# A change to a kernel

A Trainium2 kernel in Tile for eight cores. Each change is traced through the code before it is run; then its result is given, and at the end why.

## The inputs

From the reference program:

~~~python
kernel_name = 'mk_sandwich_d1_jaxref_r8_21e0ab'
~~~

The reference program's inputs, by name, type and shape, before any split over the cores:

~~~text
L0_attn_x: bfloat16 [4, 1024, 128]
L0_attn_Wq: bfloat16 [128, 128]
L0_attn_bq: bfloat16 [128]
L0_attn_Wk: bfloat16 [128, 128]
L0_attn_bk: bfloat16 [128]
L0_attn_Wv: bfloat16 [128, 128]
L0_attn_bv: bfloat16 [128]
L0_attn_Wo: bfloat16 [128, 128]
L0_attn_bo: bfloat16 [128]
L0_ffn_Wq: bfloat16 [128, 128]
L0_ffn_bq: bfloat16 [128]
L0_ffn_Wk: bfloat16 [128, 128]
L0_ffn_bk: bfloat16 [128]
L0_ffn_Wv: bfloat16 [128, 128]
L0_ffn_bv: bfloat16 [128]
L0_ffn_Wo: bfloat16 [128, 128]
L0_ffn_bo: bfloat16 [128]
L0_ffn_ln1_g: bfloat16 [128]
L0_ffn_ln1_b: bfloat16 [128]
L0_ffn_ln2_g: bfloat16 [128]
L0_ffn_ln2_b: bfloat16 [128]
L0_ffn_gate_w: bfloat16 [128, 8]
L0_ffn_gate_b: bfloat16 [8]
L0_ffn_W1: bfloat16 [8, 128, 512]
L0_ffn_b1: bfloat16 [8, 512]
L0_ffn_W2: bfloat16 [8, 512, 128]
L0_ffn_b2: bfloat16 [8, 128]
~~~

## The kernel

This version passes the check below. Parts that the changes do not touch are left out, as marked.

~~~python
import contextlib
import math
import ml_dtypes
import numpy as np
import concourse.bass as bass
from concourse import mybir
F32 = mybir.dt.float32
BF16 = mybir.dt.bfloat16
ALU = mybir.AluOpType
ACTF = mybir.ActivationFunctionType
ET = mybir.EngineType
I32 = mybir.dt.int32
GROUPS = [list(range(8))]
NB = 2
T = 1024
NQ = 256
KT = 8
H = 16
DH = 8
NE = 8
EPS = 1e-5
NEG = -1.0e30
SAFE = 75.0
EXCH = 4.0
SCALE = 1.0 / math.sqrt(DH)
def input_shard_spec():
    return {"L0_attn_x": ("core_a", None, None)}
# ... lines 28 to 75 left out
def kernel(tc, ins, outs):
# ... lines 77 to 79 left out
    A = lambda n: ins["L0_attn_" + n]
# ... lines 81 to 87 left out
    AX = mybir.AxisListType.X
    with contextlib.ExitStack() as es:
        cp = es.enter_context(tc.sbuf_pool(name="const", bufs=1))
        wp = es.enter_context(tc.sbuf_pool(name="work", bufs=2))
        sm = es.enter_context(tc.sbuf_pool(name="small", bufs=4))
        pp = es.enter_context(tc.sbuf_pool(name="probs", bufs=5))
        ps = es.enter_context(tc.psum_pool(name="ps", bufs=3))
        pa = es.enter_context(tc.psum_pool(name="pacc", bufs=1))
        pm = es.enter_context(tc.psum_pool(name="pmisc", bufs=1))
        es.enter_context(tc.manual_schedule())
        done = {("v", "a", 0, 3)}
        class Chain:
            def __init__(self, gen=None, keys=()):
                self.gen, self.keys, self.ct = gen, set(keys), 0.0
        class Clk:
            now = 0.0
            dve = 0.0
            cur = Chain()
            forced = False
        ck = Clk()
        side = []
        def spend(c, dve=False):
            ch = ck.cur
            t = max(ch.ct, ck.now)
            if dve:
                t = max(t, ck.dve)
                ck.dve = t + c
            ch.ct = t + c
        def run(ch):
            prev, ck.cur = ck.cur, ch
            try:
                next(ch.gen)
            except StopIteration:
                side.remove(ch)
            ck.cur = prev
        def step_side():
            for ch in list(side):
                while ch in side and ch.ct <= ck.now + 0.35:
                    run(ch)
        def drain_to(key):
            while key not in done:
                ch = next(c for c in side if key in c.keys)
                ck.forced = True
                run(ch)
                ck.forced = False
                if ck.cur.gen is None:
                    ck.now = max(ck.now, ch.ct)
        class Timed:
            def __init__(self, eng, cost, dve):
                self.eng, self.cost, self.dve = eng, cost, dve
            def __getattr__(self, name):
                fn = getattr(self.eng, name)
                if name in ("partition_id", "snap"):
                    return fn
                def call(*a, **k):
                    ap = k.get("in_", None) if "reduce" in name else k.get("out", None)
                    if ap is None:
                        ap = a[1] if "reduce" in name else a[0]
                    spend(self.cost(name, ap), self.dve)
                    return fn(*a, **k)
                return call
        def vcost(name, ap):
            if name == "bn_stats":
                return 0.21
            if name == "bn_aggr":
                return 0.08
            n = ap.free_size()
            return (66 + (n / 2 if n > 1024 else n)) / 960 + 0.03
        def gcost(name, ap):
            return 0.8 + 0.1 * ap.free_size() if ap.free_size() <= 16 else 0.5 + ap.free_size() * 0.002
        V_, GT = Timed(nc.vector, vcost, True), Timed(nc.gpsimd, gcost, False)
        G_, P_, A_ = nc.gpsimd, nc.tensor, nc.scalar
        def pe(c):
            spend(c + 0.3)
        def S(name="s"):
            return ps.tile([128, 1024], F32, tag="s", name=name)
        def M(name="m"):
            return pm.tile([128, 512], F32, tag="m", name=name)
        def Mb(name="mb"):
            return pm.tile([128, 1024], BF16, tag="m", name=name)
        def newacc():
            return pa.tile([128, 512], F32, tag="acc", name="acc")
        def accv(t):
            return t[:, 0:288].rearrange("p (q h c) -> p q h c", q=2, h=H)
        xt = [cp.tile([128, KT, 128], BF16, name=f"xt{b}") for b in range(NB)]
        def load_x(eng, b, hh):
            eng.dma_start(out=xt[b][:, 4 * hh : 4 * hh + 4, :],
                          in_=x[b, 512 * hh : 512 * hh + 512, :].rearrange("(k p) d -> p k d", p=128))
        warm = cp.tile([128, 8], F32, name="warm")
        zt = cp.tile([128, 512], BF16, name="zt")
        posr = cp.tile([128, T], BF16, name="posr")
        augK = cp.tile([128, 2, 8, 16], BF16, name="augK")
        augQ = cp.tile([128, 2, 8, 16], BF16, name="augQ")
        V_.memset(warm[:], 1.0)
        V_.memset(zt[:], 0.0)
        V_.memset(posr[:], 0.0)
        V_.memset(augK[:], 0.0)
        V_.memset(augQ[:], 0.0)
        brow = {l: cp.tile([1, 2, 8, 16], BF16, name="brow" + l) for l in "af"}
        for l in "af":
            V_.memset(brow[l][:], 0.0)
        A_.activation(out=warm[:, 0:1], in_=warm[:, 1:2], func=ACTF.Sqrt)
        hot = newacc()
        def heat(n):
            for _ in range(n):
                P_.matmul(hot[:, 0:512], lhsT=zt[:, 0:128], rhs=zt[:], start=True, stop=True)
        load_x(nc.sync, 0, 0)
        pid_s = nc.sync.partition_id()
        r_s = nc.sync.snap(pid_s % 4)
        perm = cp.tile([128, 160], BF16, name="perm")
        nc.sync.dma_start(out=perm[:], in_=perm_d[bass.ds(r_s, 1), :, :].rearrange("a p f -> (a p) f"))
        nc.sync.dma_start(out=posr[0:4, :], in_=pos_d[bass.ds(r_s, 1), :, :].rearrange("a p f -> (a p) f"))
        load_x(nc.sync, 0, 1)
        wr = {l + n: cp.tile([128, 128], BF16, name=l + n) for l in "af" for n in ("Wq", "Wk", "Wv", "Wo")}
        cb = cp.tile([128, 768], BF16, name="cb")
        cf = cp.tile([128, 20], F32, name="cf")
        A_.dma_start(out=wr["aWk"][:], in_=A("Wk")[:, :])
        A_.dma_start(out=wr["aWq"][:], in_=A("Wq")[:, :])
        A_.dma_start(out=cf[:], in_=cf_d[:, :])
        A_.dma_start(out=cb[:], in_=cb_d[:, :])
        G_.dma_start(out=augK[0:3, :, :, :].rearrange("p g h s -> p (g h s)"), in_=aug_d[:, :])
        G_.dma_start(out=augK[3:4, :, :, 0:8], in_=A("bk")[:].rearrange("(o g h d) -> o g h d", o=1, g=2, h=8))
        G_.dma_start(out=augQ[3:4, :, :, 0:8], in_=A("bq")[:].rearrange("(o g h d) -> o g h d", o=1, g=2, h=8))
        G_.dma_start(out=brow["a"][:, :, :, 0:8], in_=A("bk")[:].rearrange("(o g h d) -> o g h d", o=1, g=2, h=8))
        G_.dma_start(out=wr["aWv"][:], in_=A("Wv")[:, :])
        pid_v = V_.partition_id()
        g4_v = V_.snap((pid_v // 4) * 4)
        load_x(nc.sync, 1, 0)
        load_x(nc.sync, 1, 1)
        nc.sync.dma_start(out=wr["aWo"][:], in_=A("Wo")[:, :])
        rows = cp.tile([8, 128], BF16, name="rows")
        vecs = [A("bv"), Fi("bq"), Fi("bk"), Fi("bv")]
        for i, v in enumerate(vecs):
            nc.sync.dma_start(out=rows[i : i + 1, :], in_=v[:].unsqueeze(0))
        bcs = {}
        def load_bc(n, v):
            t = cp.tile([128, 128], BF16, name="bc" + n)
            nc.sync.dma_start(out=t[:], in_=v[:].unsqueeze(0).to_broadcast((128, 128)))
            bcs[n] = t
        nc.sync.dma_start(out=brow["f"][:, :, :, 0:8], in_=Fi("bk")[:].rearrange("(o g h d) -> o g h d", o=1, g=2, h=8))
        load_bc("abo", A("bo"))
        xo = [cp.tile([128, 2, 128], BF16, name=f"xo{b}") for b in range(NB)]
# ... lines 230 to 238 left out
        gb = cp.tile([128, NE], BF16, name="gb")
        nc.sync.dma_start(out=gb[:], in_=Fi("gate_b")[:].unsqueeze(0).to_broadcast((128, NE)))
        gw = cp.tile([128, NE], BF16, name="gw")
        nc.sync.dma_start(out=gw[:], in_=Fi("gate_w")[:, :])
        b2 = cp.tile([NE, 128], BF16, name="b2")
        nc.sync.dma_start(out=b2[:], in_=Fi("b2")[:, :])
        b1r = cp.tile([32, 128], BF16, name="b1r")
        nc.sync.dma_start(out=b1r[:], in_=Fi("b1")[:, :].rearrange("e (f p) -> (e f) p", p=128))
        w1 = cp.tile([128, NE, 512], BF16, name="w1")
        nc.sync.dma_start(out=w1[:], in_=Fi("W1")[:, :, :].rearrange("e d f -> d e f"))
        w2 = cp.tile([128, NE, 4, 128], BF16, name="w2")
# ... lines 250 to 252 left out
        wpad = {l + n: cp.tile([128, 2, 8, 16], BF16, name=f"{l}{n}p") for l in "af" for n in ("Wq", "Wk")}
        maskf = cp.tile([128, 8, NQ], BF16, name="maskf")
        mhalf = cp.tile([128, 8], F32, name="mhalf")
        ebase = cp.tile([128, 16], F32, name="ebase")
        Mexp = cp.tile([128, 2, 8, 16], BF16, name="Mexp")
        V = [[cp.tile([128, KT, H, 9], BF16, name=f"V{l}{b}") for b in range(NB)] for l in range(2)]
        Pd = {k: cp.tile([128, H, 128], BF16, name=f"Pd{k}") for k in (1, 2, 3)}
        for n in ("aWk", "aWq"):
            V_.memset(wpad[n][:], 0.0)
        G_.memset(V[0][0][:, :, :, 8:9], 1.0)
        G_.memset(mhalf[:], -0.5)
        G_.memset(ebase[:], math.e)
        quart = cp.tile([128, 2], F32, name="quart")
        G_.memset(quart[:], 0.25)
        ones = cp.tile([128, 1], BF16, name="ones")
        G_.memset(ones[:], 1.0)
        def pad_w(n):
            V_.tensor_copy(wpad[n][:, :, :, 0:8], wr[n][:].rearrange("p (g h d) -> p g h d", g=2, h=8))
        def stats(src, n):
            st = sm.tile([128, 8, 6], F32, tag="st", name="st")
            mv = sm.tile([128, 8, 2], F32, tag="mv", name="mv")
            for i in range(n):
                V_.bn_stats(out=st[:, i, :], in_=src(i))
            for i in range(n):
                V_.bn_aggr(out=mv[:, i, :], in_=st[:, i, :])
            return mv
        def rstd(mv, n, act=False):
            ve = sm.tile([128, 8], F32, tag="ve", name="ve")
            V_.tensor_scalar(out=ve[:, 0:n], in0=mv[:, 0:n, 1], scalar1=EPS, scalar2=None, op0=ALU.add)
            rs = sm.tile([128, 8], F32, tag="rs", name="rs")
            if act:
                sd = sm.tile([128, 8], F32, tag="sd", name="sd")
                A_.activation(out=sd[:, 0:n], in_=ve[:, 0:n], func=ACTF.Sqrt)
                V_.reciprocal(rs[:, 0:n], sd[:, 0:n])
            else:
                GT.tensor_tensor(out=rs[:, 0:n], in0=ve[:, 0:n], in1=mhalf[:, 0:n], op=ALU.pow)
            return rs
        def norm(dst, src, mv, rs, i, eng=None):
            (eng or V_).tensor_scalar(out=dst, in0=src, scalar1=mv[:, i, 0:1], scalar2=rs[:, i : i + 1], op0=ALU.subtract, op1=ALU.mult)
        def bc2(t):
            return t[:].unsqueeze(1).to_broadcast((128, 2, 128))
        def flat(t):
            return t[:].rearrange("p g h s -> p (g h s)")
        class St:
            pass
        def new_state(l, b):
            s = St()
            s.l, s.b = l, b
            s.Kp = wp.tile([128, 2, T], BF16, tag="Kp", name="Kp")
            s.qp = wp.tile([128, 2, NQ], BF16, tag="qp", name="qp")
            s.Qm = wp.tile([128, 2, 8, NQ], BF16, tag="Qm", name="Qm")
            s.V = V["af".index(l)][b]
            return s
        def mm_k(s, dst, g, kT, c0, n, stop_aug=False):
            P_.matmul(dst, lhsT=flat(wpad[s.l + "Wk"])[:, 128 * g : 128 * g + 128], rhs=kT[:, c0 : c0 + n],
                      start=True, stop=s.l == "f", skip_group_check=True)
            if s.l == "a":
                P_.matmul(dst, lhsT=flat(augK)[:, 128 * g : 128 * g + 128], rhs=posr[:, c0 : c0 + n], start=False, stop=True,
                          skip_group_check=True)
        def ev_k(s, eng, src, g, c0, n):
            o = s.Kp[:, g, c0 : c0 + n]
            if s.l == "f":
                V_.tensor_scalar(out=o, in0=src, scalar1=kbf[:, g : g + 1], scalar2=None, op0=ALU.add)
            elif eng is A_:
                A_.activation(out=o, in_=src, func=ACTF.Copy)
            else:
                eng.tensor_copy(o, src)
        def mm_q(s, dst, g, qT, c0, n, first):
            P_.matmul(dst, lhsT=flat(wpad[s.l + "Wq"])[:, 128 * g : 128 * g + 128], rhs=qT, start=first, stop=s.l == "f",
                      skip_group_check=True)
            if s.l == "a":
                P_.matmul(dst, lhsT=flat(augQ)[:, 128 * g : 128 * g + 128], rhs=posr[:, 0:n], start=False, stop=True,
                          skip_group_check=True)
        def ev_q(s, src, g, c0, n):
            b = cf[:, g : g + 1] if s.l == "a" else qbf[:, g : g + 1]
            V_.tensor_scalar(out=s.qp[:, g, c0 : c0 + n], in0=src, scalar1=SCALE, scalar2=b, op0=ALU.mult, op1=ALU.add)
        def mask_q(s, g, c0, n, eng=None):
            (eng or V_).tensor_tensor(out=s.Qm[:, g, :, c0 : c0 + n], in0=s.qp[:, g, c0 : c0 + n].unsqueeze(1).to_broadcast((128, 8, n)),
                                      in1=maskf[:, :, c0 : c0 + n], op=ALU.mult)
        def mm_v(s, dst, kT, kts):
            for i, kt in enumerate(kts):
                P_.matmul(dst[:, 128 * i : 128 * i + 128], lhsT=kT[:, 128 * kt : 128 * kt + 128], rhs=wr[s.l + "Wv"][:],
                          start=(i % 4 == 0), stop=True, skip_group_check=True)
        def ev_v(s, src, kts):
            n = len(kts)
            V_.tensor_copy(s.V[:, kts[0] : kts[0] + n, :, 0:8], src[:, 0 : 128 * n].rearrange("p (k h d) -> p k h d", k=n, h=H))
        kbm = {}
        def kbound(l):
            wk, br = flat(wpad[l + "Wk"]), brow[l][:].rearrange("p g h s -> p (g h s)")
            V_.tensor_scalar(out=br, in0=br, scalar1=1.0 / math.sqrt(128.0), scalar2=None, op0=ALU.mult)
            yield
            gp = M("gram")
            for g in range(2):
                c = slice(128 * g, 128 * g + 128)
                P_.matmul(gp[:, c], lhsT=wk[:, c], rhs=wk[:, c], start=g == 0, stop=False, skip_group_check=True)
                P_.matmul(gp[:, c], lhsT=br[:, c], rhs=br[:, c], start=False, stop=True, skip_group_check=True)
            pe(0.3)
            gm = wp.tile([128, 2, 128], BF16, tag="gm", name="gm")
            V_.tensor_tensor(out=gm[:], in0=gp[:, 0:256].rearrange("p (g c) -> p g c", g=2),
                             in1=cb[:, 640:768].unsqueeze(1).to_broadcast((128, 2, 128)), op=ALU.mult)
            yield
            hp = M("gram2")
            for g in range(2):
                P_.matmul(hp[:, 128 * g : 128 * g + 128], lhsT=gm[:, g, :], rhs=gm[:, g, :], start=g == 0, stop=True,
                          skip_group_check=True)
            pe(0.15)
            hc = wp.tile([128, 2, 128], F32, tag="hc", name="hc")
            hs = wp.tile([128, 2, 128], F32, tag="hs", name="hs")
            V_.tensor_copy(hc[:], hp[:, 0:256].rearrange("p (g c) -> p g c", g=2))
            V_.tensor_tensor(out=hs[:], in0=hc[:], in1=hc[:], op=ALU.mult)
            r = sm.tile([128, 2], F32, tag="r", name="r")
            V_.reduce_sum(r[:], hs[:], axis=AX)
            rb = sm.tile([128, 2], BF16, tag="rb", name="rb")
            V_.tensor_scalar(out=rb[:], in0=r[:], scalar1=1.0e30, scalar2=None, op0=ALU.min)
            yield
            tp = M("trace")
            P_.matmul(tp[:, 0:2], lhsT=cb[:, 640:768], rhs=rb[:], start=True, stop=True)
            pe(0.05)
            tr = sm.tile([128, 2], F32, tag="tr", name="tr")
            V_.tensor_copy(tr[:], tp[:, 0:2])
            pw = sm.tile([128, 2], F32, tag="pw", name="pw")
            GT.tensor_tensor(out=pw[:], in0=tr[:], in1=quart[:], op=ALU.pow)
            kbm[l] = cp.tile([128, 2, 8], BF16, name="kbm" + l)
            yield
            for g in range(2):
                V_.tensor_scalar(out=kbm[l][:, g, :], in0=cf[:, 11:19], scalar1=pw[:, g : g + 1], scalar2=256.0 * 1.1,
                                 op0=ALU.mult, op1=ALU.mult)
            done.add(("kb", l))
        def flag(s, c0, nq, between=None):
            drain_to(("kb", s.l))
            sq = wp.tile([128, 2, NQ], BF16, tag="sq", name="sq")
            V_.tensor_tensor(out=sq[:, :, 0:nq], in0=s.qp[:, :, c0 : c0 + nq], in1=s.qp[:, :, c0 : c0 + nq], op=ALU.mult)
            yield
            bp = M("bp")
            n = 0
            for g in range(2):
                for q in range(nq // 128):
                    P_.matmul(bp[:, 8 * n : 8 * n + 8], lhsT=sq[:, g, 128 * q : 128 * q + 128], rhs=kbm[s.l][:, g, :],
                              start=n == 0, stop=True, skip_group_check=True)
                    n += 1
            pe(0.1)
            if between:
                between()
            bm = sm.tile([128, 1], F32, tag="bm", name="bm")
            V_.reduce_max(bm[:], bp[:, 0 : 8 * n], axis=AX)
            bf = sm.tile([128, 1], BF16, tag="bf", name="bf")
            V_.tensor_scalar(out=bf[:], in0=bm[:], scalar1=SAFE * SAFE, scalar2=None, op0=ALU.is_gt)
            spend(0.1)
            yield
            cp_ = M("cnt")
            P_.matmul(cp_[0:1, 0:1], lhsT=bf[:], rhs=ones[:], start=True, stop=True)
            pe(0.05)
            s.fl = sm.tile([1, 1], I32, tag="fl", name="fl")
            V_.tensor_scalar(out=s.fl[:], in0=cp_[0:1, 0:1], scalar1=0.5, scalar2=None, op0=ALU.is_gt)
            spend(0.1)
        spec = [None]
        def branch(s, qts, nk, key):
            yield
            ahead = spec[0](key) if spec[0] and ck.forced else []
            rv = nc.values_load(s.fl[0:1, 0:1], engines=(ET.PE, ET.DVE),
                                skip_runtime_bounds_check_because="the flag is the result of a comparison")
            cur, ck.cur = ck.cur, Chain()
            keep = ck.dve
            with tc.If(rv > 0, preferred_fallthrough_block=False):
# ... lines 417 to 423 left out
            spend(0.6)
            done.add(key)
        def true_max(s, qt, nk):
            qs = slice(128 * qt, 128 * qt + 128)
            mx = sm.tile([128, 2, H], F32, tag="mx", name="mx")
            neg = None
            if s.l == "a":
                neg = wp.tile([128, T], F32, tag="neg", name="neg")
                pq = M("pq")
                po = wp.tile([128, 4, 32], BF16, tag="po", name="po")
                V_.tensor_copy(po[:], posr[:].rearrange("p (k c) -> p k c", c=128)[:, 4 * qt : 4 * qt + 4, 0:32])
                P_.matmul(pq[:, 0:1], lhsT=po[:].rearrange("p k c -> p (k c)"),
                          rhs=cb[:, 512:513], start=True, stop=True)
                pqs = sm.tile([128, 1], F32, tag="pqs", name="pqs")
                V_.tensor_copy(pqs[:], pq[:, 0:1])
                for c in range(nk // 512):
                    pk = M("pk")
                    P_.matmul(pk[:], lhsT=cb[:, 512:640], rhs=posr[:, 512 * c : 512 * c + 512], start=True, stop=True)
                    V_.tensor_scalar(out=neg[:, 512 * c : 512 * c + 512], in0=pk[:], scalar1=pqs[:, 0:1], scalar2=NEG,
                                     op0=ALU.is_gt, op1=ALU.mult)
            for h in range(H):
                for c in range(nk // 512):
# ... lines 446 to 449 left out
                    if s.l == "a":
                        sb = wp.tile([128, 512], F32, tag="scs", name="scs")
                        V_.tensor_tensor(out=sb[:], in0=sc[:], in1=neg[:, 512 * c : 512 * c + 512], op=ALU.add)
                        src = sb[:]
                    V_.reduce_max(mx[:, c, h : h + 1], src, axis=AX)
            for c in range(1, nk // 512):
                V_.tensor_tensor(out=mx[:, 0, :], in0=mx[:, 0, :], in1=mx[:, c, :], op=ALU.max)
            V_.tensor_scalar(out=Mexp[:, :, :, 14], in0=mx[:, 0, :].rearrange("p (g h) -> p g h", g=2), scalar1=-1.0,
                             scalar2=None, op0=ALU.mult)
            for g in range(2):
                mt = M("mt")
                P_.matmul(mt[:, 0:128], lhsT=flat(Mexp)[:, 128 * g : 128 * g + 128], rhs=ident, start=True, stop=True)
                V_.tensor_tensor(out=s.qp[:, g, qs], in0=s.qp[:, g, qs], in1=mt[:, 0:128], op=ALU.add)
        def transp_x(xn, tp):
            for i in range(4):
                P_.transpose(tp[:, 128 * i : 128 * i + 128], xn[:, i, :], perm[:, 0:128])
        def drain(gen):
            for _ in gen:
                pass
        def own(xT, hh, n):
            return xT[:].rearrange("p (k c) -> p k c", c=128)[:, 4 * hh : 4 * hh + n, 0:32]
        def act(eng_cost, **k):
            A_.activation(**k)
            ck.now += eng_cost
        st = {}
        s0 = st["a", 0] = new_state("a", 0)
        for n in ("aWk", "aWq"):
            pad_w(n)
        V_.tensor_copy(maskf[:, :, 0:128], cf[:, 3:11].unsqueeze(2).to_broadcast((128, 8, 128)))
        xT0 = wp.tile([128, T], BF16, tag="xT", name="xT")
        xn0 = [wp.tile([128, 4, 128], BF16, tag="xn", name="xn") for _ in range(2)]
        heat(8)
        kb = kbound("a")
        next(kb)
        next(kb)
        heat(7)
        mv0 = stats(lambda i: xt[0][:, i, :], 4)
        ve0 = sm.tile([128, 8], F32, tag="ve", name="ve")
        V_.tensor_scalar(out=ve0[:, 0:4], in0=mv0[:, 0:4, 1], scalar1=EPS, scalar2=None, op0=ALU.add)
        sd0 = sm.tile([128, 8], F32, tag="sd", name="sd")
        A_.activation(out=sd0[:, 0:4], in_=ve0[:, 0:4], func=ACTF.Sqrt)
        rs0 = sm.tile([128, 8], F32, tag="rs", name="rs")
        V_.reciprocal(rs0[:, 0:4], sd0[:, 0:4])
        A_.activation(out=warm[:, 2:3], in_=warm[:, 1:2], func=ACTF.Exp)
        for i in range(4):
            norm(xn0[0][:, i, :], xt[0][:, i, :], mv0, rs0, i)
        tp0 = Mb("tp")
        transp_x(xn0[0], tp0)
        A_.activation(out=xT0[:, 0:512], in_=tp0[:, 0:512], func=ACTF.Copy)
        next(kb)
        next(kb)
        qps = newacc()
        for g in range(2):
            mm_q(s0, qps[:, 128 * g : 128 * g + 128], g, own(xT0, 0, 4), 0, 128, g == 0)
        kps = [S("kps"), S("kps")]
        for g in range(2):
            mm_k(s0, kps[g][:, 0:512], g, xT0[:], 0, 512)
        for g in range(2):
            A_.activation(out=s0.qp[:, g, 0:128], in_=qps[:, 128 * g : 128 * g + 128], func=ACTF.Identity,
                          bias=cf[:, g : g + 1], scale=SCALE)
        for g in range(2):
            ev_k(s0, A_, kps[g][:, 0:512], g, 0, 512)
        vps = S("vps")
        mm_v(s0, vps, xT0, range(0, 4))
        mv1 = stats(lambda i: xt[0][:, 4 + i, :], 4)
        rs1 = rstd(mv1, 4)
        drain(kb)
        fl0 = flag(s0, 0, 128, lambda: mask_q(s0, 0, 0, 128))
        next(fl0)
        next(fl0)
        mask_q(s0, 1, 0, 128)
        drain(fl0)
        V_.tensor_copy(s0.V[:, 0:4, :, 0:8], vps[:, 0:512].rearrange("p (k h d) -> p k h d", k=4, h=H))
        for i in range(4):
            norm(xn0[1][:, i, :], xt[0][:, 4 + i, :], mv1, rs1, i)
        for k in (1, 2, 3):
            G_.memset(Pd[k][:, :, 0 : 32 * k], 0.0)
        G_.memset(V[0][1][:, :, :, 8:9], 1.0)
        G_.memset(Mexp[:], 0.0)
        def prep1_second():
            s, xT = s0, xT0
            yield
            tp = Mb("tp")
            transp_x(xn0[1], tp)
            pe(0.3)
            V_.tensor_copy(xT[:, 512:1024], tp[:, 0:512])
            V_.tensor_copy(maskf[:, :, 128:256], cf[:, 3:11].unsqueeze(2).to_broadcast((128, 8, 128)))
            ck.cur.ct -= 0.6
            yield
            qps = M("qps")
            for g in range(2):
                mm_q(s, qps[:, 128 * g : 128 * g + 128], g, own(xT, 1, 4), 128, 128, g == 0)
            pe(0.2)
            for g in (0, 1):
                ev_q(s, qps[:, 128 * g : 128 * g + 128], g, 128, 128)
            kps = S("kps")
            for g in range(2):
                mm_k(s, kps[:, 512 * g : 512 * g + 512], g, xT[:], 512, 512)
            for g in range(2):
                act(0.48, out=s.Kp[:, g, 512:1024], in_=kps[:, 512 * g : 512 * g + 512], func=ACTF.Copy)
            def both():
                for g in (0, 1):
                    mask_q(s, g, 128, 128)
            yield from flag(s, 128, 128, both)
            yield from branch(s, [1], T, ("a", 0, 1))
            yield from v_side(s, xT, range(4, 8))
        def k_side(s, kT):
            for g in range(2):
                yield
                kps = S("kps")
                for c in range(2):
                    mm_k(s, kps[:, 512 * c : 512 * c + 512], g, kT[:], 512 * c, 512)
                pe(0.9 if s.l == "a" else 0.5)
                o = s.Kp[:, g, :]
                if ck.forced and g == 1:
                    b = 0.0 if s.l == "a" else kbf[:, 1:2]
                    act(1.1, out=o, in_=kps[:], func=ACTF.Copy if s.l == "a" else ACTF.Identity, bias=b)
                else:
                    ev_k(s, V_, kps[:], g, 0, 1024)
                    if g == 0:
                        ck.cur.ct -= 1.1
        def q_side(s, qT):
            yield
            qps = M("qps")
            for g in range(2):
                mm_q(s, qps[:, NQ * g : NQ * g + NQ], g, qT, 0, NQ, g == 0)
            pe(0.3)
            for g in (0, 1):
                ev_q(s, qps[:, NQ * g : NQ * g + NQ], g, 0, NQ)
            def both():
                for g in (0, 1):
                    mask_q(s, g, 0, NQ)
            yield from flag(s, 0, NQ, both)
        def v_side(s, kT, kts):
            n = len(kts)
            yield
            vps = S("vps")
            mm_v(s, vps, kT, kts)
            pe(0.5)
            ev_v(s, vps, kts)
            done.add(("v", s.l, s.b, kts[-1]))
        def prep1(b):
            s = st["a", b] = new_state("a", b)
            xT = wp.tile([128, T], BF16, tag="xT", name="xT")
            xns, ms = [], []
            for hh in range(2):
                yield
                mv = stats(lambda i: xt[b][:, 4 * hh + i, :], 4)
                ms.append((mv, rstd(mv, 4)))
            for hh in range(2):
                yield
                xn = wp.tile([128, 4, 128], BF16, tag="xn", name="xn")
                for i in range(4):
                    norm(xn[:, i, :], xt[b][:, 4 * hh + i, :], *ms[hh], i)
                xns.append(xn)
            yield
            tp = Mb("tp")
            for hh in range(2):
                transp_x(xns[hh], tp[:, 512 * hh : 512 * hh + 512])
            pe(0.5)
            V_.tensor_copy(xT[:], tp[:])
            yield from q_side(s, own(xT, 0, 8))
            yield from k_side(s, xT)
            yield from branch(s, [0, 1], T, ("a", b))
            yield from v_side(s, xT, range(0, 8))
        qbf = cp.tile([128, 2], F32, name="qbf")
        kbf = cp.tile([128, 2], F32, name="kbf")
        b1c = cp.tile([128, 32], F32, name="b1c")
        cols = cp.tile([128, 8], BF16, name="cols")
        bo_bc = {}
        def consts():
            for n in ("fWk", "fWq"):
                V_.memset(wpad[n][:], 0.0)
                pad_w(n)
            for b in range(NB):
                G_.memset(V[1][b][:, :, :, 8:9], 1.0)
            tb = Mb("tb")
            P_.transpose(tb[:, 0:8], rows[:], ident[0:8, 0:8])
            pe(0.1)
            V_.tensor_copy(cols[:, 0:4], tb[:, 0:4])
            yield
            bp = M("bpc")
            for g in range(2):
                P_.matmul(bp[:, 8 * g : 8 * g + 4], lhsT=cb[:, 128 + 128 * g : 256 + 128 * g], rhs=cols[:, 0:4],
                          start=(g == 0), stop=True, skip_group_check=True)
            pe(0.1)
            bpv = bp[:, 0:16].rearrange("p (g v) -> p g v", g=2)
            V_.tensor_scalar(out=qbf[:], in0=bpv[:, :, 1], scalar1=SCALE, scalar2=None, op0=ALU.mult)
            V_.tensor_scalar(out=kbf[:], in0=bpv[:, :, 2], scalar1=cf[:, 2:3], scalar2=None, op0=ALU.add)
            for li, l in enumerate("af"):
                bvb = cp.tile([128, 128], BF16, name="bvb" + l)
                V_.tensor_copy(bvb[:], cols[:, 3 * li : 3 * li + 1].to_broadcast((128, 128)))
                yield
                bps = M("bps")
                P_.matmul(bps[:, 0:128], lhsT=bvb[:], rhs=wr[l + "Wo"][:], start=True, stop=True)
                pe(0.1)
                t = cp.tile([128, 128], F32, name="bo_bc" + l)
                V_.tensor_tensor(out=t[:], in0=bps[:, 0:128], in1=bcs[l + "bo"][:], op=ALU.add)
                bo_bc[l] = t
                yield
            done.add("consts")
            yield from kbound("f")
            yield
            tb = Mb("tb2")
            P_.transpose(tb[:, 0:32], b1r[:], ident[0:32, 0:32])
            pe(0.1)
            V_.tensor_copy(b1c[:], tb[:, 0:32])
        x1 = [cp.tile([128, 2, 128], F32, name=f"x1{b}") for b in range(NB)]
        y0 = [cp.tile([128, 2, 128], F32, name=f"y0{b}") for b in range(NB)]
        y0T = [cp.tile([128, NQ], BF16, name=f"y0T{b}") for b in range(NB)]
        yall = [cp.tile([128, 8, NQ], BF16, name=f"yall{b}") for b in range(NB)]
        ysel = [cp.tile([128, 4, NQ], BF16, name=f"ysel{b}") for b in range(NB)]
        accs = {}
        heads = {}
        def post_head(key):
            acc = accs[key]
            rden = sm.tile([128, 2, H], F32, tag="rden", name="rden")
            V_.reciprocal(rden[:], acc[:, :, :, 8])
            O = heads[key] = wp.tile([128, 2, H, 8], BF16, tag="O", name="O")
            V_.tensor_tensor(out=O[:], in0=acc[:, :, :, 0:8], in1=rden[:].unsqueeze(3).to_broadcast((128, 2, H, 8)), op=ALU.mult)
        def post(l, b, dst):
            O = heads[l, b]
# ... lines 672 to 676 left out
            OT = wp.tile([128, 256], BF16, tag="OT", name="OT")
# ... lines 678 to 686 left out
        def to_T(yb, dst):
            yield
            tp = Mb("tp")
            for q in range(2):
                P_.transpose(tp[:, 128 * q : 128 * q + 128], yb[:, q, :], ident)
            pe(0.15)
            V_.tensor_copy(dst, tp[:, 0:256])
        def mid(b):
            a = wp.tile([128, 2, 128], F32, tag="a", name="a")
# ... lines 696 to 705 left out
            yb = wp.tile([128, 2, 128], BF16, tag="yb", name="yb")
# ... lines 707 to 725 left out
        h_ = [cp.tile([128, 2, 128], F32, name=f"h{b}") for b in range(NB)]
        hT = cp.tile([128, 2 * NQ], BF16, name="hT")
        cw = [cp.tile([128, 2, NE], F32, name=f"cw{b}") for b in range(NB)]
        zacc = [cp.tile([128, 2, 128], F32, name=f"z{b}") for b in range(NB)]
        def mid2(b):
            a = wp.tile([128, 2, 128], F32, tag="a", name="a2")
# ... lines 732 to 737 left out
            hb = wp.tile([128, 2, 128], BF16, tag="yb", name="hb")
# ... lines 739 to 752 left out
            lg = sm.tile([128, 2, NE], F32, tag="lg", name="lg")
            V_.tensor_tensor(out=lg[:], in0=gp[:, 0:16].rearrange("p (q e) -> p q e", q=2),
                             in1=gb[:].unsqueeze(1).to_broadcast((128, 2, NE)), op=ALU.add)
            top = sm.tile([128, 2, 8], F32, tag="top", name="top")
            ex = sm.tile([128, 2, NE], F32, tag="ex", name="ex")
# ... lines 758 to 760 left out
            ee = sm.tile([128, 2, NE], F32, tag="ee", name="ee")
            GT.tensor_tensor(out=ee[:].rearrange("p q e -> p (q e)"), in0=ebase[:], in1=ex[:].rearrange("p q e -> p (q e)"),
                             op=ALU.pow)
            sel = sm.tile([128, 2, NE], F32, tag="sel", name="sel")
            V_.tensor_tensor(out=sel[:], in0=lg[:], in1=top[:, :, 1:2].to_broadcast((128, 2, NE)), op=ALU.is_ge)
            den = sm.tile([128, 2], F32, tag="den", name="den")
# ... lines 767 to 770 left out
            cwb = sm.tile([128, 2, NE], BF16, tag="cwb", name="cwb")
# ... lines 772 to 777 left out
            cT = sm.tile([8, 256], BF16, tag="cT", name="cT")
# ... lines 779 to 788 left out
        fin = [cp.tile([128, 2, 128], BF16, name=f"fin{b}") for b in range(NB)]
        fall = [cp.tile([128, 2, 8, 128], BF16, name=f"fall{b}") for b in range(NB)]
        def final(b):
            a = wp.tile([128, 2, 128], F32, tag="a", name="za")
# ... lines 793 to 815 left out
        def pv(s, acc, Pap, kt, q, h, first):
            P_.matmul(acc[:, q, h, :], lhsT=Pap, rhs=s.V[:, kt, h, :], start=first, stop=True, skip_group_check=True)
        def get_acc(key):
            if key not in accs:
                accs[key] = accv(newacc())
                return True
            return False
        def units1(b):
            key = ("a", b)
            for q in range(2):
                for kt in range(4 * q + 4):
                    k = max(0, kt - 4 * q)
                    lo = 32 * k
                    hs = 8 if k <= 1 else 16
                    for h0 in range(0, H, hs):
                        yield unit1(key, q, kt, k, lo, hs, h0, kt >= 4 * q)
        def unit1(key, q, kt, k, lo, hs, h0, diag):
# ... lines 833 to 836 left out
            def qk(redo=False):
# ... lines 838 to 842 left out
                for i in range(hs):
                    h = h0 + i
                    g = h // 8
                    P_.matmul(u.sv[:, i, c0 : c0 + m], lhsT=s.Kp[:, g, 128 * kt : 128 * kt + 128],
                              rhs=s.Qm[:, g, h % 8, 128 * q + lo : 128 * q + 128],
                              start=(i % nb == 0), stop=True, skip_group_check=True)
                if diag:
                    for i in range(0, hs, nb):
                        n = min(nb, hs - i)
                        P_.matmul(u.sv[:, i : i + n, c0 : c0 + 32], lhsT=ident, rhs=negm.unsqueeze(1).to_broadcast((128, n, 32)),
                                  start=False, stop=True, skip_group_check=True)
            def exp():
                u.P = pp.tile([128, 8, 128], BF16, tag="P", name="P")[:] if k == 0 else Pd[k][:, h0 : h0 + hs, :]
                A_.activation(out=u.P[:, :, lo:128], in_=u.sv[:, :, c0 : c0 + m], func=ACTF.Exp)
            def dopv():
                drain_to(("v", "a", key[1], 7 if key[1] == 1 or kt >= 4 else 3))
                first = get_acc(key)
                for i in range(hs):
                    pv(st[key], accs[key], u.P[:, i, :], kt, q, h0 + i, first and i == 0)
            u.qk, u.exp, u.pv = qk, exp, dopv
            u.w = (hs * m + 61) / 1200.0
            u.need = key if key[1] == 1 or q == 0 else ("a", 0, 1)
            return u
        def units2(b):
            for kt in range(KT):
                for h0 in range(0, H, 4):
                    yield unit2(("f", b), kt, h0)
        def unit2(key, kt, h0):
            u = St()
            def qk(redo=False):
                s = st[key]
                if not redo:
                    u.s = S()
                u.sv = u.s[:].rearrange("p (h c) -> p h c", c=NQ)
                for i in range(4):
                    h = h0 + i
                    P_.matmul(u.sv[:, i, :], lhsT=s.Kp[:, h // 8, 128 * kt : 128 * kt + 128], rhs=s.Qm[:, h // 8, h % 8, :],
                              start=(i % 2 == 0), stop=True, skip_group_check=True)
            def exp():
                u.P = pp.tile([128, 4, NQ], BF16, tag="P", name="P2")
                A_.activation(out=u.P[:], in_=u.sv, func=ACTF.Exp)
            def dopv():
                drain_to(("v", "f", key[1], 7))
                first = get_acc(key)
                for i in range(4):
                    for q in range(2):
                        pv(st[key], accs[key], u.P[:, i, 128 * q : 128 * q + 128], kt, q, h0 + i, first and i == 0 and q == 0)
            u.qk, u.exp, u.pv = qk, exp, dopv
            u.w = 0.905
# ... lines 892 to 894 left out
        def units_moe(e, t0, n, need):
            nf = 1024 // n
            box = St()
            for f0 in range(0, 4, nf):
                yield unit_moe(e, t0, n, f0, nf, box, need)
        def unit_moe(e, t0, n, f0, nf, box, need):
            u = St()
            nt = n // 128
            def qk(redo=False):
                u.s = S()
                u.sv = u.s[:].rearrange("p (f c) -> p f c", c=n)
                for i in range(nf):
                    f = f0 + i
                    P_.matmul(u.sv[:, i, :], lhsT=w1[:, e, 128 * f : 128 * f + 128], rhs=hT[:, t0 : t0 + n],
                              start=(i * n % 512 == 0), stop=True, skip_group_check=True)
            def exp():
                u.g1 = pp.tile([128, nf, n], BF16, tag="P", name="g1")
                for i in range(nf):
                    f = f0 + i
                    A_.activation(out=u.g1[:, i, :], in_=u.sv[:, i, :], func=ACTF.Gelu, bias=b1c[:, 4 * e + f : 4 * e + f + 1])
            def dopv():
                if f0 == 0:
                    nyp[0] ^= ("z", 1) in done
                    box.yp = M("yp") if nyp[0] else newacc()
                for t in range(nt):
                    for i in range(nf):
                        P_.matmul(box.yp[:, 128 * t : 128 * t + 128], lhsT=u.g1[:, i, 128 * t : 128 * t + 128],
                                  rhs=w2[:, e, f0 + i, :], start=(t == 0 and f0 + i == 0), stop=(f0 + i == 3), skip_group_check=True)
                if f0 + nf == 4:
                    for b in range(t0 // NQ, (t0 + n + NQ - 1) // NQ):
                        drain_to(("z", b))
                    for t in range(nt):
                        tt = t0 // 128 + t
                        z = zacc[tt // 2][:, tt % 2, :]
                        V_.scalar_tensor_tensor(out=z, in0=box.yp[:, 128 * t : 128 * t + 128], scalar=cw[tt // 2][:, tt % 2, e : e + 1],
                                                in1=z, op0=ALU.mult, op1=ALU.add)
            u.qk, u.exp, u.pv = qk, exp, dopv
            u.w = 1.43 if nf == 4 else 1.15
            u.need = ("h", t0 + n > NQ)
            return u
        units = []
        hooks = {}
        def add(us):
            units.extend(us)
            return len(units) - 1
# ... lines 940 to 949 left out
        def after(i):
            if i == e0:
                post_head(("a", 0))
                return [Chain(mid(0), [("f", 0), ("v", "f", 0, 7)])]
            if i == e1:
                post_head(("a", 1))
                return [Chain(mid(1), [("f", 1), ("v", "f", 1, 7)])]
            if i == e2:
                post_head(("f", 0))
                return [Chain(mid2(0), [("h", False), ("z", 0)])]
            if i == e3:
                post_head(("f", 1))
                return [Chain(mid2(1), [("h", True), ("z", 1)])]
            if i == e4:
                return [Chain(final(0))]
            return []
        done.add(("a", 0))
        LOOK = 2
        n = len(units)
        pos = [0, 0]
        def ahead(key):
            us = []
            while pos[0] - pos[1] < 3 and pos[0] < n and units[pos[0]].need == key and len(us) < 2:
                us.append(units[pos[0]])
                units[pos[0]].qk()
                pos[0] += 1
            return us
        spec[0] = ahead
        ck.forced = True
        drain(branch(s0, [0], 512, ("a", 0)))
        ck.forced = False
        ck.now = ck.dve = 0.0
        side.append(Chain(prep1_second(), [("a", 0, 1), ("v", "a", 0, 7)]))
        side.append(Chain(prep1(1), [("a", 1), ("v", "a", 1, 7)]))
        side.append(Chain(consts(), ["consts", ("kb", "f")]))
        for i in range(-LOOK, n + 1):
            while pos[0] < n and pos[0] <= i + LOOK:
                drain_to(units[pos[0]].need)
                if pos[0] <= i + LOOK:
                    units[pos[0]].qk()
                    pos[0] += 1
            if 0 <= i < n:
                units[i].exp()
                pos[1] = i + 1
            if 0 <= i - 1 < n:
                units[i - 1].pv()
                for ch in after(i - 1):
                    ch.ct = ck.dve
                    side.append(ch)
            if 0 <= i < n:
                ck.now += units[i].w
                step_side()
        A_.activation(out=warm[:, 4:5], in_=warm[:, 1:2], func=ACTF.Sqrt)
        for ch in list(side):
            while ch in side:
                run(ch)
        drain(final(1))
~~~

## The check

Each version is built for the chip and then run in the instruction-level simulator with its race detector on. The run must end, and the outputs must be finite and agree with the reference within bounds. A version can fail by a data race, a semaphore race, a deadlock, NaN or inf, wrong values, a read of memory that it has not written, or a refusal by the build. The simulator fills memory that was never written with NaN and refuses most reads of bytes that still belong to an earlier tile. Tile gives a tile its slot at its first write; tiles of one tag take their slots in the order in which the code first writes them, while other ready work may be reordered; a deadlock over slots is found when the kernel is built.

## Change 1, to the kernel above

~~~diff
--- before.py
+++ after.py
@@ -179,18 +179,18 @@
         augK = cp.tile([128, 2, 8, 16], BF16, name="augK")
         augQ = cp.tile([128, 2, 8, 16], BF16, name="augQ")
         V_.memset(warm[:], 1.0)
+        brow = {l: cp.tile([1, 2, 8, 16], BF16, name="brow" + l) for l in "af"}
         V_.memset(zt[:], 0.0)
-        V_.memset(posr[:], 0.0)
+        V_.memset(brow["a"][:], 0.0)
         V_.memset(augK[:], 0.0)
         V_.memset(augQ[:], 0.0)
-        brow = {l: cp.tile([1, 2, 8, 16], BF16, name="brow" + l) for l in "af"}
-        for l in "af":
-            V_.memset(brow[l][:], 0.0)
+        V_.memset(posr[:], 0.0)
+        V_.memset(brow["f"][:], 0.0)
         A_.activation(out=warm[:, 0:1], in_=warm[:, 1:2], func=ACTF.Sqrt)
         hot = newacc()
         def heat(n):
             for _ in range(n):
-                P_.matmul(hot[:, 0:512], lhsT=zt[:, 0:128], rhs=zt[:], start=True, stop=True)
+                P_.matmul(hot[:, 256:512], lhsT=zt[:, 0:128], rhs=zt[:, 0:256], start=True, stop=True, skip_group_check=True)
         load_x(nc.sync, 0, 0)
         pid_s = nc.sync.partition_id()
         r_s = nc.sync.snap(pid_s % 4)
@@ -205,10 +205,10 @@
         A_.dma_start(out=wr["aWq"][:], in_=A("Wq")[:, :])
         A_.dma_start(out=cf[:], in_=cf_d[:, :])
         A_.dma_start(out=cb[:], in_=cb_d[:, :])
+        G_.dma_start(out=brow["a"][:, :, :, 0:8], in_=A("bk")[:].rearrange("(o g h d) -> o g h d", o=1, g=2, h=8))
         G_.dma_start(out=augK[0:3, :, :, :].rearrange("p g h s -> p (g h s)"), in_=aug_d[:, :])
         G_.dma_start(out=augK[3:4, :, :, 0:8], in_=A("bk")[:].rearrange("(o g h d) -> o g h d", o=1, g=2, h=8))
         G_.dma_start(out=augQ[3:4, :, :, 0:8], in_=A("bq")[:].rearrange("(o g h d) -> o g h d", o=1, g=2, h=8))
-        G_.dma_start(out=brow["a"][:, :, :, 0:8], in_=A("bk")[:].rearrange("(o g h d) -> o g h d", o=1, g=2, h=8))
         G_.dma_start(out=wr["aWv"][:], in_=A("Wv")[:, :])
         pid_v = V_.partition_id()
         g4_v = V_.snap((pid_v // 4) * 4)
@@ -341,7 +341,7 @@
             wk, br = flat(wpad[l + "Wk"]), brow[l][:].rearrange("p g h s -> p (g h s)")
             V_.tensor_scalar(out=br, in0=br, scalar1=1.0 / math.sqrt(128.0), scalar2=None, op0=ALU.mult)
             yield
-            gp = M("gram")
+            gp = S("gram") if l == "a" else M("gram")
             for g in range(2):
                 c = slice(128 * g, 128 * g + 128)
                 P_.matmul(gp[:, c], lhsT=wk[:, c], rhs=wk[:, c], start=g == 0, stop=False, skip_group_check=True)
@@ -351,21 +351,25 @@
             V_.tensor_tensor(out=gm[:], in0=gp[:, 0:256].rearrange("p (g c) -> p g c", g=2),
                              in1=cb[:, 640:768].unsqueeze(1).to_broadcast((128, 2, 128)), op=ALU.mult)
             yield
-            hp = M("gram2")
+            hp = gp if l == "a" else M("gram2")
             for g in range(2):
                 P_.matmul(hp[:, 128 * g : 128 * g + 128], lhsT=gm[:, g, :], rhs=gm[:, g, :], start=g == 0, stop=True,
                           skip_group_check=True)
             pe(0.15)
-            hc = wp.tile([128, 2, 128], F32, tag="hc", name="hc")
+            r = sm.tile([128, 2], F32, tag="r", name="r")
             hs = wp.tile([128, 2, 128], F32, tag="hs", name="hs")
-            V_.tensor_copy(hc[:], hp[:, 0:256].rearrange("p (g c) -> p g c", g=2))
-            V_.tensor_tensor(out=hs[:], in0=hc[:], in1=hc[:], op=ALU.mult)
-            r = sm.tile([128, 2], F32, tag="r", name="r")
-            V_.reduce_sum(r[:], hs[:], axis=AX)
+            if l == "a":
+                for g in range(2):
+                    A_.activation(out=hs[:, g, :], in_=hp[:, 128 * g : 128 * g + 128], func=ACTF.Square, accum_out=r[:, g : g + 1])
+            else:
+                hc = wp.tile([128, 2, 128], F32, tag="hc", name="hc")
+                V_.tensor_copy(hc[:], hp[:, 0:256].rearrange("p (g c) -> p g c", g=2))
+                V_.tensor_tensor(out=hs[:], in0=hc[:], in1=hc[:], op=ALU.mult)
+                V_.reduce_sum(r[:], hs[:], axis=AX)
             rb = sm.tile([128, 2], BF16, tag="rb", name="rb")
             V_.tensor_scalar(out=rb[:], in0=r[:], scalar1=1.0e30, scalar2=None, op0=ALU.min)
             yield
-            tp = M("trace")
+            tp = hp if l == "a" else M("trace")
             P_.matmul(tp[:, 0:2], lhsT=cb[:, 640:768], rhs=rb[:], start=True, stop=True)
             pe(0.05)
             tr = sm.tile([128, 2], F32, tag="tr", name="tr")
@@ -478,27 +482,26 @@
         V_.tensor_copy(maskf[:, :, 0:128], cf[:, 3:11].unsqueeze(2).to_broadcast((128, 8, 128)))
         xT0 = wp.tile([128, T], BF16, tag="xT", name="xT")
         xn0 = [wp.tile([128, 4, 128], BF16, tag="xn", name="xn") for _ in range(2)]
-        heat(8)
-        kb = kbound("a")
-        next(kb)
-        next(kb)
-        heat(7)
+        heat(22)
         mv0 = stats(lambda i: xt[0][:, i, :], 4)
         ve0 = sm.tile([128, 8], F32, tag="ve", name="ve")
         V_.tensor_scalar(out=ve0[:, 0:4], in0=mv0[:, 0:4, 1], scalar1=EPS, scalar2=None, op0=ALU.add)
         sd0 = sm.tile([128, 8], F32, tag="sd", name="sd")
         A_.activation(out=sd0[:, 0:4], in_=ve0[:, 0:4], func=ACTF.Sqrt)
+        kb = kbound("a")
+        next(kb)
         rs0 = sm.tile([128, 8], F32, tag="rs", name="rs")
         V_.reciprocal(rs0[:, 0:4], sd0[:, 0:4])
         A_.activation(out=warm[:, 2:3], in_=warm[:, 1:2], func=ACTF.Exp)
         for i in range(4):
             norm(xn0[0][:, i, :], xt[0][:, i, :], mv0, rs0, i)
+        next(kb)
         tp0 = Mb("tp")
         transp_x(xn0[0], tp0)
         A_.activation(out=xT0[:, 0:512], in_=tp0[:, 0:512], func=ACTF.Copy)
         next(kb)
-        next(kb)
-        qps = newacc()
+        heat(4)
+        qps = hot
         for g in range(2):
             mm_q(s0, qps[:, 128 * g : 128 * g + 128], g, own(xT0, 0, 4), 0, 128, g == 0)
         kps = [S("kps"), S("kps")]
@@ -507,19 +510,21 @@
         for g in range(2):
             A_.activation(out=s0.qp[:, g, 0:128], in_=qps[:, 128 * g : 128 * g + 128], func=ACTF.Identity,
                           bias=cf[:, g : g + 1], scale=SCALE)
+        next(kb)
         for g in range(2):
             ev_k(s0, A_, kps[g][:, 0:512], g, 0, 512)
-        vps = S("vps")
+        vps = M("vps")
         mm_v(s0, vps, xT0, range(0, 4))
+        V_.tensor_copy(s0.V[:, 0:4, :, 0:8], vps[:, 0:512].rearrange("p (k h d) -> p k h d", k=4, h=H))
+        heat(4)
         mv1 = stats(lambda i: xt[0][:, 4 + i, :], 4)
-        rs1 = rstd(mv1, 4)
         drain(kb)
         fl0 = flag(s0, 0, 128, lambda: mask_q(s0, 0, 0, 128))
         next(fl0)
         next(fl0)
         mask_q(s0, 1, 0, 128)
         drain(fl0)
-        V_.tensor_copy(s0.V[:, 0:4, :, 0:8], vps[:, 0:512].rearrange("p (k h d) -> p k h d", k=4, h=H))
+        rs1 = rstd(mv1, 4)
         for i in range(4):
             norm(xn0[1][:, i, :], xt[0][:, 4 + i, :], mv1, rs1, i)
         for k in (1, 2, 3):
@@ -981,7 +986,7 @@
         ck.now = ck.dve = 0.0
         side.append(Chain(prep1_second(), [("a", 0, 1), ("v", "a", 0, 7)]))
         side.append(Chain(prep1(1), [("a", 1), ("v", "a", 1, 7)]))
-        side.append(Chain(consts(), ["consts", ("kb", "f")]))
+        late = [Chain(consts(), ["consts", ("kb", "f")])]
         for i in range(-LOOK, n + 1):
             while pos[0] < n and pos[0] <= i + LOOK:
                 drain_to(units[pos[0]].need)
@@ -998,6 +1003,8 @@
                     side.append(ch)
             if 0 <= i < n:
                 ck.now += units[i].w
+                if late and ("a", 0, 1) in done:
+                    side.append(late.pop())
                 step_side()
         A_.activation(out=warm[:, 4:5], in_=warm[:, 1:2], func=ACTF.Sqrt)
         for ch in list(side):
~~~

### Trace

1. The diff, hunk by hunk.
   - Setup: the `brow` tiles are made earlier and the DVE memsets are reordered. `heat` now writes `hot[:, 256:512]` from `zt[:, 0:256]`.
   - Pool DMA queue: the `brow["a"]` load moves ahead of the `augK`/`augQ` loads.
   - `kbound`: for "a", gram, gram2 and trace share one `S("gram")` tile (tag s, 3 slots of 2 banks) instead of three M tiles (tag m, one bank). ScalarE `Square` with `accum_out` replaces copy, multiply and reduce.
   - Start-up: `heat(22)`, the steps of `kb` move, two `heat(4)` are added, `qps = hot`, `vps = M("vps")`, the V copy is earlier and `rstd(mv1, 4)` later.
   - Main loop: the `consts` chain goes into `late` and joins `side` once `("a", 0, 1)` is done.

2. Setup. Is each tile cleared before its DMA? `V_.memset(brow["a"][:], 0.0)`, those of `augK`, `augQ` and `posr`, and `V_.memset(brow["f"][:], 0.0)` are all issued before `load_x(nc.sync, 0, 0)` and every later DMA. Each DMA overlaps its memset, so Tile orders the two. `warm` is still written before the `Sqrt` reads it, and `zt` before `heat`. Nothing is lost.

3. `heat` shapes: lhsT is 128x128, rhs is 128x256, and the output is 256 fp32 columns at byte 1024 of one bank, ending at 2048. It fits. Columns 0:256 of `hot` remain unwritten until `mm_q`, and only those are read, after it.

4. `qps = hot`: does the flag `start=True` of the second `heat(4)` spoil q? By the Trainium skill's PSUM page, such a matmul clears the written-bits of the bank and not its data. Both q groups are already complete: for g=0 and g=1, the `Wq` matmul and then the `augQ` matmul with stop=True. For g=1 `start` is False, but g=0's start cleared the bank, so columns 128:256 are overwritten and then added to. The heat before it set bits only at 256:512, and those were cleared anyway.

5. Is that heat a bank collision with the ScalarE `Identity` reads of `qps`? The bytes are disjoint but the bank is the same. They lie in one tensor, and Tile serializes any same-bank pair of two engines within a tensor, so the heat waits for the reads. Those reads precede it in program order and need only work that is also earlier. The wait is satisfiable.

6. Tag acc, one slot: earlier `hot`, `qps`, then the accumulators. Now it is `hot`, then the first `get_acc`. The last access of `hot` is the second `heat(4)`, issued before any unit. The slot frees.

7. The generator's steps. `kbound` has four yields: br scale; gram and gm; gram2 and rb; trace and pw. The calls are `next(kb)` after the sqrt (br), after the norms (gram), after the xT0 copy (gram2), after the q activations (trace), then `drain(kb)` writes `kbm` and adds `("kb", "a")`. That comes before `flag`'s `drain_to(("kb", s.l))`. The count is five pieces, all run.

8. The shared gram tile. gram: g=0 start clears the bank; g=1 finds clear bits, overwrites, then the br product adds. gm is read by DVE. gram2 with `hp = gp` overwrites 0:256 after that read, a write-after-read within one tile which Tile tracks; the data dependence on `gm` forces it too. Its g=0 start clears the bits, so g=1 overwrites instead of adding to the old gram. trace writes `tp[:, 0:2]` with start=True; it needs `rb`, which needs `r`, which needs both Squares. No old partial sum survives.

9. `A_.activation(... func=ACTF.Square, accum_out=r[:, g : g + 1])`: ScalarE may read PSUM; `hs` and `r` are fp32 in SBUF. Does the result equal the former `reduce_sum(r[:], hs[:])`? Column g gets the sum over 128 squares, which is the same quantity. The Trainium skill says the accumulator output sums fp32 results along the free dimension. Nothing printed shows an accumulation onto earlier contents of `r`, and each column has a single writer. The bound carries a 1.1 margin, so rounding has slack. `hc` remains for "f" only.

10. Tag s order: gram, kps[0], kps[1], filling three slots without a wait. The next S is a unit's qk in `ahead`, which needs a free slot, and gram's will do; gram's last read is `V_.tensor_copy(tr[:], tp[:, 0:2])`, issued long before. Formerly `vps` was a user of this tag, so the pressure did not rise. The redo inside `branch` is partly left out, but it begins with gram and both kps tiles finished.

11. Tag m, one slot: `tp0`, `vps`, `bp`, `cnt`. `vps` waits for ScalarE's `xT0` copy, which precedes it. `vps` uses 4x128 fp32, exactly one bank, with start at i=0. `bp` waits for the DVE copy of `vps`, now issued directly after `mm_v` and ahead of the flag. Had that copy stayed after `drain(fl0)`, `bp` would have waited on it behind `bm`; the moved line closes this.

12. Can the in-order queues cycle? PE: heat, gram, transposes, gram2, heat, q, k, trace, v, heat, bp. DVE: stats, br, reciprocal, norms, gm, rb, tr, V copy, stats, kbm, flag work. ScalarE: sqrt, exp, xT0 copy, Squares, q, K copies. gram2 needs gm; the transposes need the norms; the Squares need gram2; trace needs rb; v needs `xT0`. Pool's pw needs tr and kbm needs pw. Every edge runs forward in program order.

13. `rs1 = rstd(mv1, 4)` is later but still before `norm(xn0[1]...)`; the ring `rs` holds four, and `mv1` stays live. The order rs0, rs1 is unchanged.

14. `late`: can a `drain_to` look for "consts" or `("kb", "f")` before the chain is in `side`, so that `next(c for c in side ...)` finds nothing? For batch 0, q=0 gives 2+2+1+1=6 units; unit 6 needs `("a", 0, 1)`. If units1(0) is first in the left-out `add` calls, pos reaches 6 at i=4, where the drain finishes that branch; the chain joins at the end of that trip at the latest. The users are in the chains started by `after(e0)` and later. Batch 0's pass has 20 units, so e0 is past trip 19. Batch-1 prep drains only "a" keys.

15. Does the later start leave `b1c` unwritten for the first Gelu? It has no key and depends on `step_side`. Start moves by about five trips, against about 40 attention units of layer a and 64 of layer f before the MoE; `flag` for "f" already forces all but the tail. That tail runs within a few trips. M tiles in `consts` are all consumed before each yield, so `consts` holds no M tile while another chain runs. The use of "consts" in `mid` is left out; the verdict does not lean on it.

16. Weighing: no fault was found. The riskiest new access is the heat into the bank of `qps` while ScalarE reads it, closed by same-tensor bank ordering and by both q groups being complete before the bit clear. Next is the triple use of the gram tile, closed by `rb`'s dependence. Residual doubt lies in the accumulator form and the left-out lines. The version is expected to pass.

Verdict before the run: it passes the check (chance of passing: 85 in 100).

### Result

The version passed the check.

## Why change 1 passed

A near version deadlocked:

~~~text
concourse.bass_interp.DeadlockException: Deadlock detected!
Tile tp_1839 (needed by I-1840, InstMatmult from kernel.py::679) is waiting for a slot of tag 'm' of pool 'pmisc' (bufs=1); all of that tag's slots are held by gram_1710.
If the tiles on a line above must be live at the same time, raise bufs= for their tag or give some of them another tag.
Core 0, ins I-1841, InstMatmult from kernel.py::679 deadlocked waiting for instruction I-1840, InstMatmult from kernel.py::679 to start in instruction I-1841
Core 0, ins I-1843, InstTensorCopy from kernel.py::147 deadlocked waiting for instruction I-1841, InstMatmult from kernel.py::679 to complete in instruction I-1843
[cut]
~~~

From that version to this one:

~~~diff
--- before.py
+++ after.py
@@ -342,5 +342,5 @@
             V_.tensor_scalar(out=br, in0=br, scalar1=1.0 / math.sqrt(128.0), scalar2=None, op0=ALU.mult)
             yield
-            gp = hp = S("gram") if l == "a" else M("gram")
+            gp = S("gram") if l == "a" else M("gram")
             for g in range(2):
                 c = slice(128 * g, 128 * g + 128)
@@ -352,4 +352,5 @@
                              in1=cb[:, 640:768].unsqueeze(1).to_broadcast((128, 2, 128)), op=ALU.mult)
             yield
+            hp = gp if l == "a" else M("gram2")
             for g in range(2):
                 P_.matmul(hp[:, 128 * g : 128 * g + 128], lhsT=gm[:, g, :], rhs=gm[:, g, :], start=g == 0, stop=True,
@@ -369,5 +370,5 @@
             V_.tensor_scalar(out=rb[:], in0=r[:], scalar1=1.0e30, scalar2=None, op0=ALU.min)
             yield
-            tp = hp
+            tp = hp if l == "a" else M("trace")
             P_.matmul(tp[:, 0:2], lhsT=cb[:, 640:768], rhs=rb[:], start=True, stop=True)
             pe(0.05)
~~~

The change lets kbound("a") keep one PSUM tile, `gp = S("gram") if l == "a" else M("gram")`, alive across two yields, those after `gm` and after `rb`. The easiest place to break is doing the same for "f": `pm` is `bufs=1` with the single tag m, and `side` interleaves kbound("f") with other chains that take M tiles.

The passing version keeps three separate tiles for "f": `M("gram")`, `M("gram2")` and `M("trace")`. Each has its last reader (`gm`, `hc`, `tr`) issued before the next yield, so kbound("f") holds no live M tile when another chain runs. For "a" the shared tile is in tag s, which has three slots, so `tp0 = Mb("tp")` between its stages does not compete with it; the start-up takes gram and two kps, exactly three.

The near version wrote `gp = hp = S("gram") if l == "a" else M("gram")` and `tp = hp`, so "f" held one M tile from gram to the trace. Its message says tp_1839 waits for tag 'm' of `pmisc` (bufs=1), held by gram_1710. The waiting tp likely belongs to another side chain; the left-out lines hide which. gram's remaining matmuls likely come after tp's in PE order, so the slot cannot free. The one-slot limit comes from the code and the message.

On a chip. No chip run of this version is shown, and a pass in the simulator leaves that open.

The trace in hindsight. The forecast was right. Step 15 decides it: "M tiles in `consts` are all consumed before each yield", which holds for `tb`, `bp`, `bps` and kbound("f")'s three tiles. Step 10 covers "a", where gram and two kps fill the three slots, and step 8 covers the reuse inside the shared tile.

No step fails in its conclusion, but step 8's "gm is read by DVE" is a slip: DVE reads the gram tile and writes `gm`, which PE then reads.

Step 16 ranked the heat beside `qps` first and the shared gram tile second; the near version's run shows the M-tile lifetime was the closer risk. The pass settles, for the simulator, that the `Square` accumulator form builds and runs, though not its value, which only feeds the flag, and it settles the doubt over the late start of `consts`. Steps 10, 14 and 15 leaned partly on left-out lines: the tile taken in unit1, the `add` calls, and `mid`.

To carry over. When a generator that is interleaved with others starts to reuse one PSUM tile across its yields, check that tile's tag: under `tc.manual_schedule()`, with one slot, and other chains that can take a tile of that tag in between, have every such tile's last access issued before the yield, for each argument the generator is called with.
